# A change to a kernel

A Trainium2 kernel in Tile for eight cores. Each change is traced through the code before it is run; then its result is given, and at the end why.

## The reference

~~~python
import numpy as np
import jax
import jax.numpy as jnp
def _softmax(x, axis=-1):
    return jax.nn.softmax(x, axis=axis)
def _gelu(x):
    return jax.nn.gelu(x, approximate=True)
def _silu(x):
    return jax.nn.silu(x)
def _sigmoid(x):
    return jax.nn.sigmoid(x)
def _layernorm(x, axis=-1, eps=1e-05):
    m = jnp.mean(x, axis=axis, keepdims=True)
    v = jnp.var(x, axis=axis, keepdims=True)
    return (x - m) / jnp.sqrt(v + eps)
def _scatter_add(tgt, idx, src, axis=0):
    return tgt.at[idx].add(src)
def _segment_sum(src, seg, n):
    return jax.ops.segment_sum(src, seg, n)
kernel_name = 'mk_cond_seq_d1_seqx_r4_0f0baf'
def setup_float32(seed: int=0):
    np.random.seed(seed)
    _w = jnp.asarray
    def _rec_inputs():
        import jax
        import jax.numpy as jnp
        _rk = jax.random.key(0)
        x = -0.0003482 + 1 * jax.random.normal(jax.random.fold_in(_rk, 1), (2, 1024, 288), jnp.float32)
        _lenS = 1024 - jax.random.randint(jax.random.fold_in(_rk, 7), (2,), 0, max(1, 1024 // 4) + 1, jnp.int32)
        _lenS2 = 1024 - jax.random.randint(jax.random.fold_in(_rk, 8), (2,), 0, max(1, 1024 // 4) + 1, jnp.int32)
        cond_1152 = -0.00342701 + 1.00097 * jax.random.normal(jax.random.fold_in(_rk, 11), (2, 288), jnp.float32)
        return (x, cond_1152)
    x, cond_1152 = _rec_inputs()
    def _L0_cond_setup():
        import jax, jax.numpy as jnp
        import numpy as np
        B, T, D, H = (64, 64, 288, 16)
        HD = D // H
        EPS = 1e-06
        def _ln(x):
            mu = jnp.mean(x, axis=-1, keepdims=True)
            var = jnp.var(x, axis=-1, keepdims=True)
            return (x - mu) * jax.lax.rsqrt(var + EPS)
        def _modulate(x, shift, scale):
            return x * (1.0 + scale[:, None, :]) + shift[:, None, :]
        def _attn(x, Wq, Wk, Wv, Wp, bp):
            b, t, d = x.shape
            q = (x @ Wq).reshape(b, t, H, HD).transpose(0, 2, 1, 3)
            k = (x @ Wk).reshape(b, t, H, HD).transpose(0, 2, 1, 3)
            v = (x @ Wv).reshape(b, t, H, HD).transpose(0, 2, 1, 3)
            scores = jnp.einsum('bhqd,bhkd->bhqk', q, k) / np.sqrt(HD)
            mask = jnp.triu(jnp.ones((t, t), bool), k=1)
            scores = jnp.where(mask, -jnp.inf, scores)
            w = jax.nn.softmax(scores, axis=-1)
            ctx = jnp.einsum('bhqk,bhkd->bhqd', w, v).transpose(0, 2, 1, 3).reshape(b, t, d)
            return ctx @ Wp + bp
        def _mlp(x, W1, b1, W2, b2):
            return jax.nn.silu(x @ W1 + b1) @ W2 + b2
        key = jax.random.key(0)
        ks = jax.random.split(key, 12)
        s = lambda fan_in: 1.0 / np.sqrt(fan_in)
        return {'x': jax.random.normal(ks[0], (B, T, D), jnp.float32), 'c': jax.random.normal(ks[1], (B, D), jnp.float32), 'Wq': jax.random.normal(ks[2], (D, D), jnp.float32) * s(D), 'Wk': jax.random.normal(ks[3], (D, D), jnp.float32) * s(D), 'Wv': jax.random.normal(ks[4], (D, D), jnp.float32) * s(D), 'Wp': jax.random.normal(ks[5], (D, D), jnp.float32) * s(D), 'bp': jnp.zeros((D,), jnp.float32), 'W1': jax.random.normal(ks[6], (D, 4 * D), jnp.float32) * s(D), 'b1': jnp.zeros((4 * D,), jnp.float32), 'W2': jax.random.normal(ks[7], (4 * D, D), jnp.float32) * s(4 * D), 'b2': jnp.zeros((D,), jnp.float32), 'Wa': jax.random.normal(ks[8], (D, 6 * D), jnp.float32) * s(D), 'ba': jnp.zeros((6 * D,), jnp.float32)}
    _L0_cond_all = _L0_cond_setup()
    _L0_cond_in = {k: v for k, v in _L0_cond_all.items() if k in ('Wq', 'Wk', 'Wv', 'Wp', 'bp', 'W1', 'b1', 'W2', 'b2', 'Wa', 'ba')}
    del _L0_cond_all
    return {'x': x, 'cond_1152': cond_1152, 'L0_cond_Wq': _L0_cond_in['Wq'], 'L0_cond_Wk': _L0_cond_in['Wk'], 'L0_cond_Wv': _L0_cond_in['Wv'], 'L0_cond_Wp': _L0_cond_in['Wp'], 'L0_cond_bp': _L0_cond_in['bp'], 'L0_cond_W1': _L0_cond_in['W1'], 'L0_cond_b1': _L0_cond_in['b1'], 'L0_cond_W2': _L0_cond_in['W2'], 'L0_cond_b2': _L0_cond_in['b2'], 'L0_cond_Wa': _L0_cond_in['Wa'], 'L0_cond_ba': _L0_cond_in['ba']}
def reference_float32(x, cond_1152, L0_cond_Wq, L0_cond_Wk, L0_cond_Wv, L0_cond_Wp, L0_cond_bp, L0_cond_W1, L0_cond_b1, L0_cond_W2, L0_cond_b2, L0_cond_Wa, L0_cond_ba):
    import jax
    import jax.numpy as jnp
    def _L0_cond_ref(x, c, Wq, Wk, Wv, Wp, bp, W1, b1, W2, b2, Wa, ba):
        import jax, jax.numpy as jnp
        import numpy as np
        B, T, D, H = (64, 64, 288, 16)
        HD = D // H
        EPS = 1e-06
        def _ln(x):
            mu = jnp.mean(x, axis=-1, keepdims=True)
            var = jnp.var(x, axis=-1, keepdims=True)
            return (x - mu) * jax.lax.rsqrt(var + EPS)
        def _modulate(x, shift, scale):
            return x * (1.0 + scale[:, None, :]) + shift[:, None, :]
        def _attn(x, Wq, Wk, Wv, Wp, bp):
            b, t, d = x.shape
            q = (x @ Wq).reshape(b, t, H, HD).transpose(0, 2, 1, 3)
            k = (x @ Wk).reshape(b, t, H, HD).transpose(0, 2, 1, 3)
            v = (x @ Wv).reshape(b, t, H, HD).transpose(0, 2, 1, 3)
            scores = jnp.einsum('bhqd,bhkd->bhqk', q, k) / np.sqrt(HD)
            mask = jnp.triu(jnp.ones((t, t), bool), k=1)
            scores = jnp.where(mask, -jnp.inf, scores)
            w = jax.nn.softmax(scores, axis=-1)
            ctx = jnp.einsum('bhqk,bhkd->bhqd', w, v).transpose(0, 2, 1, 3).reshape(b, t, d)
            return ctx @ Wp + bp
        def _mlp(x, W1, b1, W2, b2):
            return jax.nn.silu(x @ W1 + b1) @ W2 + b2
        mod = jax.nn.silu(c) @ Wa + ba
        sh_msa, sc_msa, g_msa, sh_mlp, sc_mlp, g_mlp = jnp.split(mod, 6, axis=1)
        x = x + g_msa[:, None, :] * _attn(_modulate(_ln(x), sh_msa, sc_msa), Wq, Wk, Wv, Wp, bp)
        x = x + g_mlp[:, None, :] * _mlp(_modulate(_ln(x), sh_mlp, sc_mlp), W1, b1, W2, b2)
        return x
    x = _L0_cond_ref(x, cond_1152, L0_cond_Wq, L0_cond_Wk, L0_cond_Wv, L0_cond_Wp, L0_cond_bp, L0_cond_W1, L0_cond_b1, L0_cond_W2, L0_cond_b2, L0_cond_Wa, L0_cond_ba)
    return x
_drawn_inputs = setup_float32
def setup_float32(seed=0):
    import zlib
    import numpy as np
    out = dict(_drawn_inputs(seed))
    spreads = {'L0_cond_bp': (0.0, 0.1),
     'L0_cond_b1': (0.0, 0.1),
     'L0_cond_b2': (0.0, 0.1),
     'L0_cond_ba': (0.0, 0.1)}
    factors = {}
    for name, (base, spread) in spreads.items():
        noise = np.random.default_rng([zlib.crc32(name.encode()), seed]).standard_normal(out[name].shape)
        drawn = base * np.exp(spread * noise) if base else spread * noise
        out[name] = jnp.asarray(drawn.astype(out[name].dtype))
    for name, factor in factors.items():
        out[name] = (out[name] * factor).astype(out[name].dtype)
    return out
def setup_inputs():
    return {k: jnp.asarray(v).astype(jnp.bfloat16) for k, v in setup_float32(0).items()}
def reference(**inputs):
    out = reference_float32(**{k: v.astype(jnp.float32) for k, v in inputs.items()})
    return jax.tree.map(lambda v: v.astype(jnp.bfloat16), out)
~~~

## The kernel

This version passes the check below.

~~~python
from contextlib import ExitStack
import numpy as np
import ml_dtypes
import concourse.bass as bass
from concourse import mybir
from concourse.libnrt import (
    PhysicalAddress,
    get_dma_mask_from_physical,
    logical_to_physical_core_id,
)
BF = mybir.dt.bfloat16
F32 = mybir.dt.float32
ACT = mybir.ActivationFunctionType
ALU = mybir.AluOpType
POOL = mybir.EngineType.Pool
BRANCHING = [
    mybir.EngineType.PE,
    mybir.EngineType.Activation,
    mybir.EngineType.DVE,
    mybir.EngineType.Pool,
]
RL_MIN, RL_MAX = 1e-20, 1e25
T, D, H, HD, HID = 1024, 288, 16, 18, 1152
VW = HD + 1
NC3 = 3
CW = 96
EPS = 1e-6
SCALE = 1.0 / float(np.sqrt(HD))
GROUP = [list(range(8))]
def _diagonal_unit(m0, q0):
    unit = [(m0 + i, q0 + 32 * i, 32, 32 * i) for i in range(4)]
    off = 128
    for i in range(3):
        unit.append((m0 + i, q0 + 32 * i + 32, 96 - 32 * i, off))
        off += 96 - 32 * i
    return unit
UNITS = {
    "A": _diagonal_unit(0, 0),
    "B1": [(m, 128, 128, 128 * m) for m in range(4)],
    "B2": _diagonal_unit(4, 128),
}
UCOLS = {"A": 320, "B1": 512, "B2": 320}
def input_shard_spec():
    return {
        "x": ("core_a", None, None),
        "cond_1152": ("core_a", None),
    }
def _constants():
    ident = np.eye(128, dtype=np.float32)
    sel = np.zeros((128, 4), np.float32)
    for h in range(4):
        sel[32 * h + HD, h] = 1.0
    base = np.concatenate([ident, sel], axis=1).astype(ml_dtypes.bfloat16)
    p = np.arange(128)[:, None]
    c = np.arange(32)[None, :]
    masks = []
    for j in range(4):
        m = (4 * c + j >= 4 * (p % 32) + p // 32).astype(np.float32)
        masks.append(np.tile(m, (1, 4)))
    return base, np.stack(masks).astype(ml_dtypes.bfloat16)
def heads_view(w, off, n=4):
    a = w[:, off : off + 32]
    return bass.AP(a.tensor, a.offset, [a.ap[0], (HD, n), (1, 32)])
def kernel(tc, ins, outs):
    nc = tc.nc
    x = ins["x"]
    out = outs[0]
    base_np, masks_np = _constants()
    base_d = nc.inline_tensor(base_np, name="const_base")
    masks_d = nc.inline_tensor(masks_np, name="const_masks")
    W = lambda k: ins["L0_cond_" + k]
    with tc.sbuf_pool(name="sb", bufs=1) as sb, tc.sbuf_pool(
        name="wk", bufs=2
    ) as wk, tc.manual_schedule():
        front = ExitStack()
        ps_f = front.enter_context(tc.psum_pool(name="ps_f", bufs=8, reuse_waits="tile"))
        def fmisc(shape, dt, nm):
            return ps_f.tile(shape, dt, name=nm, tag="f")
        ccol = sb.tile([CW, NC3], BF, name="ccol")
        nc.scalar.dma_start(
            out=ccol[:], in_=ins["cond_1152"][0, :].rearrange("(c p) -> p c", p=CW)
        )
        base = sb.tile([128, 132], BF, name="base")
        nc.gpsimd.dma_start(out=base[:], in_=base_d[:, :])
        ident = base[:, 0:128]
        sel4 = base[:, 128:132]
        wa = sb.tile([CW + 1, NC3, 6 * D], BF, name="wa")
        wa_d = W("Wa").rearrange("(c p) n -> p c n", p=CW)
        pid = nc.sync.partition_id()
        j = pid % 4
        xin = sb.tile([128, 2, D], BF, name="xin")
        xr = x[0, :, :].rearrange("(i f) d -> i f d", f=4)
        nc.sync.dma_start(
            out=xin[:],
            in_=xr[:, bass.ds(j, 1), :].rearrange("(t p) o d -> p (t o) d", p=128),
        )
        nc.sync.dma_start(out=wa[0:CW, :, 0 : 2 * D], in_=wa_d[:, :, 0 : 2 * D])
        nc.scalar.dma_start(
            out=wa[CW : CW + 1, 2, :], in_=W("ba").rearrange("(o n) -> o n", o=1)
        )
        WPAD = NC3 * D + 16
        wqd = sb.tile([CW, WPAD], BF, name="wqd")
        wkd = sb.tile([CW, WPAD], BF, name="wkd")
        wv = sb.tile([CW, NC3, D], BF, name="wv")
        def load_qk(t, nm):
            nc.sync.dma_start(
                out=t[:, 0 : NC3 * D].rearrange("p (c n) -> p c n", c=NC3),
                in_=W(nm).rearrange("(c p) n -> p c n", p=CW),
            )
        load_qk(wkd, "Wk")
        nc.sync.dma_start(
            out=wa[0:CW, :, 3 * D : 5 * D], in_=wa_d[:, :, 3 * D : 5 * D]
        )
        nc.sync.dma_start(out=wv[:], in_=W("Wv").rearrange("(c p) n -> p c n", p=CW))
        load_qk(wqd, "Wq")
        for c0 in (2 * D, 5 * D):
            nc.sync.dma_start(out=wa[0:CW, :, c0 : c0 + D], in_=wa_d[:, :, c0 : c0 + D])
        mask = sb.tile([128, 4, 32], BF, name="mask")
        nc.sync.dma_start(
            out=mask[:].rearrange("p a b -> p (a b)"),
            in_=masks_d[bass.ds(j, 1), :, :].rearrange("o p c -> p (o c)"),
        )
        v_all = sb.tile([128, 8 * H * VW + 16], BF, name="v_all")
        nc.vector.memset(v_all[:, 8 * H * VW :], 0.0)
        zz = sb.tile([128, 512], BF, name="zz")
        nc.vector.memset(zz[:].bitcast(F32), 0.0)
        warm = sb.tile([128, 1], F32, name="warm")
        nc.vector.memset(warm[:], 0.0)
        nc.scalar.activation(warm[:], warm[:], ACT.Tanh)
        vl = sb.tile([128, 2, H, VW], BF, name="vl")
        nc.vector.memset(vl[:], 1.0)
        wp = sb.tile([128, 4, D], BF, name="wp")
        nc.vector.memset(wp[:].rearrange("p a b -> p (a b)").bitcast(F32), 0.0)
        nc.vector.memset(wkd[:, NC3 * D :], 0.0)
        nc.vector.memset(wqd[:, NC3 * D :], 0.0)
        scol = sb.tile([CW + 1, NC3], BF, name="scol")
        nc.vector.memset(scol[CW : CW + 1, :], 1.0)
        xmt = [sb.tile([CW + 1, NC3, 128], BF, name=f"xmt{q}") for q in range(2)]
        for q in range(2):
            nc.vector.memset(xmt[q][CW : CW + 1, 2, :], 1.0)
        neghalf = sb.tile([128, 2], F32, name="neghalf")
        nc.gpsimd.memset(neghalf[:], -0.5)
        wp_d = W("Wp").rearrange("(g h d) n -> h d g n", g=4, h=4, d=HD)
        for h in range(4):
            nc.sync.dma_start(out=wp[32 * h : 32 * h + HD, :, :], in_=wp_d[h])
        bpb = sb.tile([128, D], BF, name="bpb")
        b2b = sb.tile([128, D], BF, name="b2b")
        nc.sync.dma_start(
            out=bpb[:], in_=W("bp").rearrange("(o n) -> o n", o=1).broadcast_to([128, D])
        )
        nc.sync.dma_start(
            out=b2b[:], in_=W("b2").rearrange("(o n) -> o n", o=1).broadcast_to([128, D])
        )
        w2 = sb.tile([128, 9, D], BF, name="w2")
        w1 = sb.tile([CW + 1, NC3, HID], BF, name="w1")
        kt_all = sb.tile([128, 2, 2, 4, 2, 128], BF, name="kt_all")
        nc.gpsimd.memset(
            kt_all[:].rearrange("p a b c d e -> p (a b c d e)").bitcast(F32), 0.0
        )
        gath = [sb.tile([128, 2, 4, D], BF, name=f"gath{q}") for q in range(2)]
        note = sb.tile([16, 2, 8, 32], BF, name="note")
        ktl = sb.tile([128, 2, 2, 2, 128], BF, name="ktl")
        qt = sb.tile([128, 4, 256], BF, name="qt")
        ol = [sb.tile([128, D], BF, name=f"ol{q}") for q in range(2)]
        def kk(c):
            return CW + 1 if c == 2 else CW
        def ln_stats(src, n, nm):
            st = wk.tile([128, n, 6], F32, name="st" + nm)
            mv = wk.tile([128, n, 2], F32, name="mv" + nm)
            rs = wk.tile([128, n], F32, name="rs" + nm)
            for t in range(n):
                nc.vector.bn_stats(st[:, t, :], src[:, t, :])
            for t in range(n):
                nc.vector.bn_aggr(mv[:, t, :], st[:, t, :])
            nc.vector.tensor_scalar_add(rs[:], mv[:, :, 1], EPS)
            nc.gpsimd.tensor_tensor(rs[:], rs[:], neghalf[:, 0:n], ALU.pow)
            return mv, rs
        def ln_apply(src, n, dst, mv, rs):
            for t in range(n):
                nc.vector.tensor_scalar(
                    dst[:, t, :], src[:, t, :], mv[:, t, 0:1], rs[:, t : t + 1],
                    ALU.subtract, ALU.mult,
                )
        def transpose_chunk(src, n, c, alloc):
            pt = alloc([CW, n * 128], BF, f"pt{c}")
            for t in range(n):
                nc.tensor.transpose(
                    pt[:, t * 128 : (t + 1) * 128],
                    src[:, t, c * CW : (c + 1) * CW],
                    ident,
                )
            return pt
        def modulate(pt, dst, mod, c, act=True):
            sc = mod[:, 3 + c : 4 + c]
            sh = mod[:, c : c + 1]
            if c == 1 and act:
                nc.scalar.activation(
                    dst[0:CW, c, :], pt[:], ACT.Identity, bias=sh, scale=sc
                )
            else:
                nc.vector.tensor_scalar(
                    dst[0:CW, c, :], pt[:], sc, sh, ALU.mult, ALU.add
                )
        def mod_cols(dst, o0, n, nm, alloc):
            pt = alloc([CW, n], F32, nm)
            for o in range(n):
                for c in range(NC3):
                    nc.tensor.matmul(
                        pt[:, o : o + 1],
                        lhsT=wa[0 : kk(c), c, (o0 + o) * CW : (o0 + o + 1) * CW],
                        rhs=scol[0 : kk(c), c : c + 1],
                        start=(c == 0),
                        stop=(c == 2),
                    )
            return dst, pt
        def mod_evacuate(dst, pt):
            nc.vector.tensor_copy(out=dst[:, 0:3], in_=pt[:, 0:3])
            nc.vector.tensor_scalar_add(dst[:, 3:6], pt[:, 3:6], 1.0)
        def keep_warm(n, pz):
            for _ in range(n):
                nc.tensor.matmul(
                    pz[:], lhsT=zz[:, 0:128], rhs=zz[:], start=True, stop=True
                )
        for count in (3, 3, 2, 2):
            keep_warm(count, fmisc([128, 512], F32, "pz"))
        with tc.collective(
            replica_groups=GROUP,
            shared_outs=[kt_all[:], v_all[:], gath[0][:], gath[1][:], note[:]],
            sems=10,
        ) as cc:
            th0 = sb.tile([CW, NC3], F32, name="th0")
            nc.scalar.activation(th0[:], ccol[:], ACT.Tanh, scale=0.5)
            nc.vector.tensor_scalar(th0[:], th0[:], 1.0, 0.5, ALU.add, ALU.mult)
            nc.vector.tensor_mul(scol[0:CW, :], th0[:], ccol[:])
            sbc = sb.tile([CW + 1, NC3, 128], BF, name="sbc")
            nc.vector.tensor_copy(
                out=sbc[:], in_=scol[:].unsqueeze(2).to_broadcast([CW + 1, NC3, 128])
            )
            mod1 = sb.tile([CW, 6], F32, name="mod1")
            xh = sb.tile([128, 2, D], BF, name="xh")
            mv, rs = ln_stats(xin, 2, "a")
            wkp = sb.tile([CW, NC3, 4, 128], BF, name="wkp")
            wqp = sb.tile([CW, NC3, 4, 128], BF, name="wqp")
            def widen(dst, src):
                for c in range(NC3):
                    nc.vector.tensor_copy(
                        out=dst[:, c].rearrange("p g (h d) -> p (g h) d", d=32),
                        in_=heads_view(src, c * D, 16),
                    )
            widen(wkp, wkd)
            made = mod_cols(mod1, 0, 6, "pmod1", fmisc)
            ln_apply(xin, 2, xh, mv, rs)
            mod_evacuate(*made)
            keep_warm(3, fmisc([128, 512], F32, "pz"))
            xm = sb.tile([CW, NC3, 256], BF, name="xm")
            pts = [transpose_chunk(xh, 2, c, fmisc) for c in range(NC3)]
            for c in range(NC3):
                modulate(pts[c], xm, mod1, c)
            mod2 = sb.tile([CW, 6], F32, name="mod2")
            made = mod_cols(mod2, 9, 6, "pmod2", fmisc)
            def project(w, g, dst, act, alloc=fmisc):
                ps = alloc([128, 256], F32, "pp")
                if len(dst.shape) == 3:
                    ev = ps[:].rearrange("p (a b) -> p a b", a=2)
                else:
                    ev = ps[:]
                for c in range(NC3):
                    nc.tensor.matmul(
                        ps[:], lhsT=w[:, c, g], rhs=xm[:, c, :],
                        start=(c == 0), stop=(c == 2),
                    )
                if act:
                    nc.scalar.copy(out=dst, in_=ev)
                else:
                    nc.vector.tensor_copy(out=dst, in_=ev)
            for g in range(2):
                project(wkp, g, ktl[:, :, 0, g], g == 1)
            mod_evacuate(*made)
            widen(wqp, wqd)
            for t in range(2):
                pv = fmisc([128, D], F32, "pv")
                for c in range(NC3):
                    nc.tensor.matmul(
                        pv[:],
                        lhsT=xm[:, c, t * 128 : (t + 1) * 128],
                        rhs=wv[:, c, :],
                        start=(c == 0),
                        stop=(c == 2),
                    )
                dst = vl[:, t, :, 0:HD]
                srcv = pv[:].rearrange("p (h d) -> p h d", d=HD)
                if t == 0:
                    nc.vector.tensor_copy(out=dst, in_=srcv)
                else:
                    nc.scalar.copy(out=dst, in_=srcv)
            for g in range(2):
                project(wqp, g, qt[:, g], g % 2 == 1)
            for g in range(2):
                project(wkp, 2 + g, ktl[:, :, 1, g], True)
            def phys(arm, rank):
                return logical_to_physical_core_id(
                    arm.logical - arm.logical % 8 + rank, arm.node_id_4, trn_type="TRN2"
                )
            def send_peers(arm, sem, pieces):
                r = arm.logical % 8
                ranks = [(r & 4) | ((r + 1 + k) & 3) for k in range(4)]
                for rk in ranks:
                    ph = phys(arm, rk)
                    pa = PhysicalAddress.from_phys(ph, node_id=arm.node_id_4)
                    cc.remote_dma_fused(
                        [
                            bass.RemoteDMATransfer(
                                dma_engine_mask=get_dma_mask_from_physical(
                                    int(arm) % 128, ph
                                ),
                                pieces=[
                                    (
                                        [bass.Src(src)],
                                        [
                                            bass.Dst(
                                                dst, rid=pa.rid, pnc=pa.pnc,
                                                write_sem=sem.sem,
                                            )
                                        ],
                                    )
                                    for src, dst in pieces
                                ],
                            )
                        ],
                        local_sem=cc.sems[7],
                    )
            def k_pieces(me, half, gp):
                return [
                    (
                        ktl[32 * h : 32 * h + HD, half, gp].rearrange("p a b -> p (a b)"),
                        kt_all[32 * h : 32 * h + HD, half, gp, me].rearrange(
                            "p a b -> p (a b)"
                        ),
                    )
                    for h in range(4)
                ]
            def v_piece(me, m):
                return (
                    vl[32 * (m % 4) : 32 * (m % 4) + 32, m // 4].rearrange(
                        "p h d -> p (h d)"
                    ),
                    v_all[32 * me : 32 * me + 32, m * H * VW : (m + 1) * H * VW],
                )
            for arm in tc.SwitchCoreId([POOL], n=128):
                me = arm.logical % 4
                send_peers(arm, cc.sems[0], k_pieces(me, 0, 0))
                send_peers(arm, cc.sems[1], [v_piece(me, m) for m in range(4)])
                send_peers(arm, cc.sems[2], k_pieces(me, 0, 1))
                send_peers(arm, cc.sems[3], k_pieces(me, 1, 0) + k_pieces(me, 1, 1))
                send_peers(arm, cc.sems[4], [v_piece(me, m) for m in range(4, 8)])
            nc.gpsimd.dma_start(out=w2[:], in_=W("W2").rearrange("(c p) n -> p c n", p=128))
            nc.gpsimd.dma_start(out=w1[0:CW], in_=W("W1").rearrange("(c p) n -> p c n", p=CW))
            nc.gpsimd.dma_start(
                out=w1[CW : CW + 1, 2, :], in_=W("b1").rearrange("(o n) -> o n", o=1)
            )
            HALF = 4 * H * VW
            cc.wait_inc(cc.sems[0], 64, acquire=[kt_all[:, 0, 0]])
            cc.wait_inc(cc.sems[1], 64, acquire=[v_all[:, 0:HALF]])
            cc.wait_inc(cc.sems[2], 64, acquire=[kt_all[:, 0, 1]])
            cc.wait_inc(cc.sems[3], 64, acquire=[kt_all[:, 1]])
            cc.wait_inc(cc.sems[4], 64, acquire=[v_all[:, HALF:]])
            kt = sb.tile([128, 2, 2, 8, 4, 32], BF, name="kt")
            def reorder(gp, half):
                for g2 in range(2):
                    m0 = 4 * half
                    nc.vector.tensor_copy(
                        out=kt[:, gp, g2, m0 : m0 + 4].rearrange("p m j i -> p j m i"),
                        in_=kt_all[:, half, gp, :, g2].rearrange(
                            "p j (m i) -> p j m i", m=4
                        ),
                    )
            reorder(0, 0)
            front.close()
            attn = ExitStack()
            ps_s = attn.enter_context(
                tc.psum_pool(name="ps_s", bufs=3, reuse_waits="tile")
            )
            ps_c = attn.enter_context(
                tc.psum_pool(name="ps_c", bufs=1, reuse_waits="tile")
            )
            ps_m = attn.enter_context(
                tc.psum_pool(name="ps_m", bufs=1, reuse_waits="tile")
            )
            def misc(shape, dt, nm):
                return ps_m.tile(shape, dt, name=nm, tag="misc")
            def big(shape, dt, nm):
                return ps_s.tile(shape, dt, name=nm, tag="s")
            wps = sb.tile([128, 4, D], BF, name="wps")
            xb = sb.tile([128, 2, D], F32, name="xb")
            b2g = sb.tile([128, D], F32, name="b2g")
            w2s = sb.tile([128, 9, D], BF, name="w2s")
            gh = sb.tile([128, D], BF, name="gh")
            def gate(col, nm):
                pg = misc([128, D], F32, nm)
                for c in range(NC3):
                    nc.tensor.matmul(
                        pg[:],
                        lhsT=sbc[0 : kk(c), c, :],
                        rhs=wa[0 : kk(c), c, col : col + D],
                        start=(c == 0),
                        stop=(c == 2),
                    )
                return pg
            def gated_weights():
                p1 = gate(2 * D, "g_msa")
                yield
                g1 = sb.tile([128, D], BF, name="g1")
                nc.vector.tensor_copy(out=g1[:], in_=p1[:])
                bg = sb.tile([128, D], F32, name="bg")
                nc.gpsimd.tensor_mul(bg[:], g1[:], bpb[:])
                nc.gpsimd.tensor_add(
                    xb[:], xin[:], bg[:].unsqueeze(1).to_broadcast([128, 2, D])
                )
                cc.wait_inc(
                    cc.sems[7], 20 * 16, acquire_for_writing=[ktl[:], vl[:]],
                    block_collective=True,
                )
                nc.gpsimd.tensor_mul(
                    wps[:], wp[:], g1[:].unsqueeze(1).to_broadcast([128, 4, D])
                )
                yield
                p2 = gate(5 * D, "g_mlp")
                yield
                g2 = sb.tile([128, D], BF, name="g2")
                nc.vector.tensor_copy(out=g2[:], in_=p2[:])
                nc.gpsimd.tensor_scalar_mul(gh[:], g2[:], 0.5)
                nc.gpsimd.tensor_mul(b2g[:], g2[:], b2b[:])
                yield
            def scores(kind, g):
                s = [big([128, 2, 512], F32, f"s{i}") for i in range(2)]
                for m, q0, n, off in UNITS[kind]:
                    for h4 in range(4):
                        r0 = 32 * h4
                        nc.tensor.matmul(
                            s[h4 // 2][:, h4 % 2, off : off + n],
                            lhsT=kt[r0 : r0 + HD, g // 2, g % 2, m].rearrange(
                                "p j i -> p (j i)"
                            ),
                            rhs=qt[r0 : r0 + HD, g, q0 : q0 + n],
                            start=True,
                            stop=True,
                        )
                return s
            def expo(kind, s, p):
                ncol = UCOLS[kind]
                nc.scalar.activation(p[:, :, 0:ncol], s[:, :, 0:ncol], ACT.Exp, scale=SCALE)
            def causal(kind, p):
                if kind != "B1":
                    v = p[:, :, 0:128]
                    m_ = mask[:].rearrange("p a b -> p (a b)").unsqueeze(1)
                    nc.vector.tensor_mul(v, v, m_.to_broadcast([128, 4, 128]))
            def context(kind, g, p, ctx):
                for i, (m, q0, n, off) in enumerate(UNITS[kind]):
                    for h4 in range(4):
                        h = 4 * g + h4
                        c0 = g * 128 + q0 % 128
                        nc.tensor.matmul(
                            ctx[32 * h4 : 32 * h4 + 32, c0 : c0 + n],
                            lhsT=v_all[:, (m * H + h) * VW : (m * H + h) * VW + 32],
                            rhs=p[:, h4, off : off + n],
                            start=(i == 0 and kind != "B2"),
                            stop=False,
                            skip_group_check=True,
                            tile_position=(0, 32 * h4),
                        )
            def add_zeros(g, count, ctx):
                for _ in range(count):
                    nc.tensor.matmul(
                        ctx[0:32, g * 128 : g * 128 + 128],
                        lhsT=zz[:, 0:32],
                        rhs=zz[:, 0:128],
                        start=False,
                        stop=False,
                        skip_group_check=True,
                        tile_position=(0, 0),
                    )
            o_again = sb.tile([128, D], BF, name="o_again")
            ok = sb.tile([128, 32], BF, name="ok")
            flag = sb.tile([1, 1], mybir.dt.int32, name="flag")
            total = sb.tile([1, 1], F32, name="total")
            ones = sb.tile([128, 1], BF, name="ones")
            nc.gpsimd.memset(ones[:], 1.0)
            rl_all = sb.tile([128, 32], F32, name="rl_all")
            low = sb.tile([128, 32], BF, name="low")
            high = sb.tile([128, 32], BF, name="high")
            def check_sums():
                nc.gpsimd.tensor_scalar(low[:], rl_all[:], RL_MIN, None, ALU.is_ge)
                nc.gpsimd.tensor_scalar(high[:], rl_all[:], RL_MAX, None, ALU.is_le)
                nc.gpsimd.tensor_mul(ok[:], low[:], high[:])
            def normalize(parts, cn, ctx, alloc, first):
                gs = sum(parts, [])
                n = len(gs)
                cs = wk.tile([128, n, 128], BF, name="cs")
                for part in parts:
                    i, k = part[0] - gs[0], len(part)
                    nc.vector.tensor_copy(
                        out=cs[:, i : i + k].rearrange("p g q -> p (g q)"),
                        in_=ctx[:, part[0] * 128 : (part[0] + k) * 128],
                    )
                    yield
                pl = alloc([128, 4 * n], F32, "pl")
                for i in range(n):
                    nc.tensor.matmul(
                        pl[:, 4 * i : 4 * i + 4], lhsT=cs[:, i], rhs=sel4,
                        start=True, stop=True,
                    )
                yield
                rl = rl_all[:, first : first + 4 * n]
                nc.vector.reciprocal(rl, pl[:])
                rb = wk.tile([128, n, 4, 32], BF, name="rb")
                nc.vector.tensor_copy(
                    out=rb[:].rearrange("p n h r -> p (n h) r"),
                    in_=rl.unsqueeze(2).to_broadcast([128, 4 * n, 32]),
                )
                yield
                pb = alloc([128, n, 128], F32, "pb")
                for i in range(n):
                    nc.tensor.matmul(
                        pb[:, i], lhsT=rb[:, i].rearrange("p a b -> p (a b)"), rhs=ident,
                        start=True, stop=True,
                    )
                yield
                nc.vector.tensor_mul(cn[:, gs[0] : gs[0] + n, :], cs[:], pb[:])
                yield
            def tail_tiles(q):
                t = lambda nm, shape, dt: sb.tile(shape, dt, name=f"{nm}_{q}")
                return dict(
                    x1=t("x1", [128, 1, D], F32),
                    x2=t("x2", [128, 1, D], BF),
                    x1b=t("x1b", [128, D], F32),
                    u=t("u", [128, 9, 128], BF),
                    tt=[t(f"tt{k}", [128, 384], F32) for k in range(3)],
                )
            tiles_of = [tail_tiles(q) for q in range(2)]
            def tail(qb, cn, banks, again=False):
                po = banks("po", [128, D], F32)
                for g in range(3):
                    nc.tensor.matmul(
                        po[:], lhsT=cn[:, g, :], rhs=wps[:, g, :],
                        start=(g == 0), stop=False,
                    )
                if qb == 1:
                    yield
                nc.tensor.matmul(
                    po[:], lhsT=cn[:, 3, :], rhs=wps[:, 3, :], start=False, stop=True
                )
                yield
                x1, x2, x1b, u, tts = (
                    tiles_of[qb][nm] for nm in ("x1", "x2", "x1b", "u", "tt")
                )
                nc.vector.tensor_add(x1[:, 0, :], po[:], xb[:, qb, :])
                mv, rs = ln_stats(x1, 1, "m")
                nc.gpsimd.tensor_add(x1b[:], x1[:, 0, :], b2g[:])
                if qb == 0 and not again:
                    for c3 in range(3):
                        nc.gpsimd.tensor_mul(
                            w2s[:, 3 * c3 : 3 * c3 + 3],
                            w2[:, 3 * c3 : 3 * c3 + 3],
                            gh[:].unsqueeze(1).to_broadcast([128, 3, D]),
                        )
                yield
                ln_apply(x1, 1, x2, mv, rs)
                yield
                xm = xmt[qb]
                pts = banks("pt", [CW, NC3, 128], BF)
                for c in range(NC3):
                    transpose_chunk(x2, 1, c, lambda s_, d_, n_: pts[c])
                yield
                for c in range(NC3):
                    modulate(pts[c], xm, mod2, c, act=(qb == 1))
                yield
                def hidden(k):
                    ph = banks(f"ph{k}", [128, 384], F32)
                    for c in range(NC3):
                        for c3 in range(3):
                            c9 = 3 * k + c3
                            nc.tensor.matmul(
                                ph[:, c3 * 128 : (c3 + 1) * 128],
                                lhsT=w1[0 : kk(c), c, c9 * 128 : (c9 + 1) * 128],
                                rhs=xm[0 : kk(c), c, :],
                                start=(c == 0 and c3 == 0),
                                stop=(c == 2),
                                skip_group_check=True,
                            )
                    tt = tts[k]
                    nc.scalar.activation(tt[:], ph[:], ACT.Tanh, scale=0.5)
                    return ph, tt
                def gated(k, ph, tt):
                    nc.vector.scalar_tensor_tensor(
                        u[:, 3 * k : 3 * k + 3, :].rearrange("p a b -> p (a b)"),
                        tt[:],
                        1.0,
                        ph[:],
                        ALU.add,
                        ALU.mult,
                    )
                def project_down(c9s):
                    for c9 in c9s:
                        nc.tensor.matmul(
                            pw[:], lhsT=u[:, c9, :], rhs=w2s[:, c9, :],
                            start=(c9 == 0), stop=(c9 == 8),
                        )
                h0 = hidden(0)
                yield
                h1 = hidden(1)
                yield
                gated(0, *h0)
                yield
                if qb == 0:
                    gated(1, *h1)
                    yield
                h2 = hidden(2)
                if qb == 1:
                    gated(1, *h1)
                yield
                gated(2, *h2)
                yield
                pw = banks("pw", [128, D], F32)
                project_down(range(6))
                yield
                project_down(range(6, 9))
                yield
                if again:
                    nc.vector.tensor_add(o_again[:], pw[:], x1b[:])
                    nc.gpsimd.tensor_copy(out=ol[qb][:], in_=o_again[:])
                else:
                    nc.vector.tensor_add(ol[qb][:], pw[:], x1b[:])
                yield
            def recv(qb, b):
                return cc.sems[5 + qb if b == 0 else 8 + qb]
            def to_rank0(arm, dst, src, sem):
                ph = phys(arm, 0)
                pa = PhysicalAddress.from_phys(ph, node_id=arm.node_id_4)
                cc.remote_dma(
                    dst,
                    src,
                    remote_sem=sem,
                    pid=pa.pnc,
                    routing_id=pa.rid,
                    dma_engine_mask=get_dma_mask_from_physical(int(arm) % 128, ph),
                )
            def send_block(arm, qb):
                r = arm.logical % 8
                to_rank0(arm, gath[qb][:, r // 4, r % 4, :], ol[qb][:], recv(qb, r // 4))
            def announce(arm, qb):
                r = arm.logical % 8
                to_rank0(arm, note[:, qb, r], zz[0:16, 0:32], recv(1, r // 4))
            def store_block(qb):
                dst = out.rearrange("b (q p j) d -> q p b j d", q=2, p=128, j=4)[qb]
                for b in range(2):
                    nc.sync.dma_start(
                        out=dst[:, b].rearrange("p j d -> p (j d)"),
                        in_=gath[qb][:, b].rearrange("p j d -> p (j d)"),
                    )
            work = [("A", g) for g in range(4)]
            for g in range(4):
                work += [("B1", g), ("B2", g)]
            PAD = [0, 4, 8, 4, 0, 8, 8, 8, 8, 3, 0, 0]
            n = len(work)
            cn = [sb.tile([128, 4, 128], BF, name=f"cn{q}") for q in range(2)]
            def shared(nm, shape, dt):
                if nm == "ph1":
                    return big([128, 2, 512], dt, nm)[:, 0, 0:384]
                if nm == "pw":
                    return ps_c.tile(shape, dt, name=nm, tag="ctx")
                t = misc(shape, dt, nm)
                return [t[:, c] for c in range(NC3)] if nm == "pt" else t
            def idle(count, ps):
                for _ in range(count):
                    nc.tensor.matmul(
                        ps, lhsT=zz[:, 0:128], rhs=zz[:, 0:256], start=True, stop=True
                    )
            def begin(k):
                kind, g = work[k]
                p = wk.tile([128, 4, 512], BF, name="p", bufs=3)
                s = scores(kind, g)
                for i in range(2):
                    expo(kind, s[i], p[:, 2 * i : 2 * i + 2])
                return p
            ctx = [ps_c.tile([128, 512], F32, name="ctx_a", tag="ctx"), None]
            p_of = {0: begin(0)}
            project(wqp, 2, qt[:, 2], False, misc)
            gates_done = gated_weights()
            def mask_probs(k):
                causal(work[k][0], p_of[k])
            def attend(k):
                kind, g = work[k]
                qb = 0 if kind == "A" else 1
                if k == 4:
                    ctx[1] = ps_c.tile([128, 512], F32, name="ctx_b", tag="ctx")
                context(kind, g, p_of.pop(k), ctx[qb])
                add_zeros(g, PAD[k], ctx[qb])
            def advance(gen):
                try:
                    next(gen)
                    return True
                except StopIteration:
                    return False
            norm0 = normalize([[0, 1], [2, 3]], cn[0], ctx[0], misc, 0)
            tail0 = tail(0, cn[0], shared)
            on_pe = {5: norm0, 6: norm0, 7: tail0, 9: tail0}
            on_dve = {2: norm0, 4: norm0, 5: norm0, 6: norm0, 7: tail0, 8: tail0, 9: tail0}
            for k in range(n):
                if k + 1 < n:
                    p_of[k + 1] = begin(k + 1)
                if k > 0:
                    attend(k - 1)
                if k in on_pe:
                    next(on_pe[k])
                if k == 5:
                    add_zeros(0, 8, ctx[1])
                if k == 0:
                    reorder(1, 0)
                mask_probs(k)
                if k == 3:
                    reorder(0, 1)
                if k == 4:
                    reorder(1, 1)
                if k in on_dve:
                    next(on_dve[k])
                if k == 0:
                    project(wqp, 3, qt[:, 3], False, misc)
                    for _ in range(1):
                        nc.tensor.matmul(
                            ctx[0][:], lhsT=zz[:, 0:128], rhs=zz[:], start=True, stop=True
                        )
                if k in (1, 4):
                    advance(gates_done)
                    advance(gates_done)
            next(tail0)
            next(tail0)
            norm_b = normalize([[0, 1, 2]], cn[1], ctx[1], big, 16)
            norm_c = normalize([[3]], cn[1], ctx[1], big, 28)
            next(norm_b)
            next(tail0)
            attend(n - 1)
            next(norm_c)
            next(norm_b)
            next(norm_c)
            idle(4, ctx[1][:, 0:256])
            next(norm_b)
            next(norm_c)
            next(norm_b)
            next(norm_c)
            idle(3, ctx[1][:, 0:256])
            bank = [big([128, 2, 512], F32, f"last{i}") for i in range(3)]
            last_banks = {
                "po": bank[0][:, 0, 0:D],
                "pt": [
                    t_[0:CW, 0:64].bitcast(BF)
                    for t_ in (bank[0][:, 1], bank[1][:, 0], bank[2][:, 0])
                ],
                "pw": bank[1][:, 1, 0:D],
                "ph1": bank[0][:, 1, 0:384],
                "ph2": bank[2][:, 1, 0:384],
            }
            def last_bank(nm, shape, dt):
                return last_banks[nm] if nm in last_banks else misc(shape, dt, nm)
            allowed = sb.tile([128, 4, 128], BF, name="allowed")
            negative = sb.tile([128, 512], F32, name="negative")
            sm = sb.tile([128, 1024], F32, name="sm")
            top = sb.tile([128, 1], F32, name="top")
            pe = sb.tile([128, 1024], BF, name="pe")
            pet = sb.tile([128, 8, 128], BF, name="pet")
            rsum = sb.tile([128, 1], F32, name="rsum")
            o_all = sb.tile([128, 4, 4, 32], BF, name="o_all")
            def attention_again():
                nc.vector.memset(allowed[:], 0.0)
                nc.vector.memset(o_all[:], 0.0)
                for m in range(4):
                    nc.vector.tensor_copy(
                        out=allowed[:, m, 32 * m : 32 * m + 32], in_=mask[:, 0, :]
                    )
                    if m < 3:
                        nc.vector.memset(allowed[:, m, 32 * m + 32 :], 1.0)
                flip = bank[0][:, 0].bitcast(BF)[:, 0:512]
                for m in range(4):
                    nc.tensor.transpose(
                        flip[:, 128 * m : 128 * m + 128], allowed[:, m], ident
                    )
                nc.vector.tensor_scalar(
                    negative[:], flip, 1.0, 1e30, ALU.subtract, ALU.mult
                )
                for qb in range(2):
                    keys = 4 * (qb + 1)
                    for h in range(H):
                        g, h4 = h // 4, h % 4
                        r0 = 32 * h4
                        for half in range(qb + 1):
                            ps = bank[half][:, 0]
                            nc.tensor.matmul(
                                ps,
                                lhsT=qt[r0 : r0 + HD, g, 128 * qb : 128 * qb + 128],
                                rhs=kt[
                                    r0 : r0 + HD, g // 2, g % 2, 4 * half : 4 * half + 4
                                ].rearrange("p m j i -> p (m j i)"),
                                start=True,
                                stop=True,
                            )
                            dst = sm[:, 512 * half : 512 * half + 512]
                            if half == qb:
                                nc.vector.tensor_add(dst, ps, negative[:])
                            else:
                                nc.vector.tensor_copy(out=dst, in_=ps)
                        nc.vector.reduce_max(
                            top[:], sm[:, 0 : 128 * keys], axis=mybir.AxisListType.X
                        )
                        nc.vector.tensor_scalar_mul(top[:], top[:], -SCALE)
                        nc.scalar.activation(
                            pe[:, 0 : 128 * keys], sm[:, 0 : 128 * keys], ACT.Exp,
                            bias=top[:, 0:1], scale=SCALE,
                        )
                        pt = bank[2][:, 0].bitcast(BF)
                        for m in range(keys):
                            nc.tensor.transpose(
                                pt[:, 128 * m : 128 * m + 128],
                                pe[:, 128 * m : 128 * m + 128],
                                ident,
                            )
                        nc.vector.tensor_copy(
                            out=pet[:, 0:keys].rearrange("p m q -> p (m q)"),
                            in_=pt[:, 0 : 128 * keys],
                        )
                        pc = bank[1][:, 1, 0:VW]
                        for m in range(keys):
                            c0 = (m * H + h) * VW
                            nc.tensor.matmul(
                                pc, lhsT=pet[:, m], rhs=v_all[:, c0 : c0 + VW],
                                start=(m == 0), stop=(m == keys - 1),
                            )
                        nc.vector.reciprocal(rsum[:], pc[:, HD : HD + 1])
                        nc.vector.tensor_scalar_mul(
                            o_all[:, g, h4, 0:HD], pc[:, 0:HD], rsum[:, 0:1]
                        )
                    for g in range(4):
                        flip = bank[0][:, 1].bitcast(BF)[:, 0:128]
                        nc.tensor.transpose(
                            flip, o_all[:, g].rearrange("p h d -> p (h d)"), ident
                        )
                        nc.vector.tensor_copy(out=cn[qb][:, g], in_=flip)
                    redo_banks = dict(last_banks)
                    redo_banks["ph0"] = bank[2][:, 0, 0:384]
                    redo = tail(qb, cn[qb], lambda nm, shape, dt: redo_banks[nm], True)
                    while advance(redo):
                        pass
            last = tail(1, cn[1], last_bank)
            next(norm_b)
            next(last)
            next(norm_c)
            check_sums()
            next(last)
            next(tail0)
            next(tail0)
            count = bank[2][0:1, 0, 0:32]
            nc.tensor.matmul(count, lhsT=ones[:], rhs=ok[:], start=True, stop=True)
            next(last)
            nc.vector.reduce_sum(total[:], count, axis=mybir.AxisListType.X)
            next(tail0)
            nc.vector.tensor_scalar(flag[:], total[:], 128.0 * 32 - 0.5, None, ALU.is_gt)
            next(tail0)
            next(last)
            next(tail0)
            next(last)
            next(last)
            next(tail0)
            why = "a flag of 0 or 1 made above"
            plain_pool = nc.values_load(
                flag[0:1, 0:1], engines=[POOL], skip_runtime_bounds_check_because=why
            )
            for arm in tc.SwitchCoreId([POOL], n=128):
                with tc.If(plain_pool != 0):
                    announce(arm, 0)
                    send_block(arm, 0)
            while advance(last):
                pass
            plain = nc.values_load(
                flag[0:1, 0:1], engines=BRANCHING, skip_runtime_bounds_check_because=why
            )
            with tc.If(plain == 0):
                attention_again()
            for arm in tc.SwitchCoreId([POOL], n=128):
                with tc.If(plain_pool == 0):
                    announce(arm, 0)
                    send_block(arm, 0)
                announce(arm, 1)
                send_block(arm, 1)
                if arm.logical % 8 == 0:
                    cc.wait_inc(recv(0, 0), 4 * 16, acquire=[gath[0][:, 0]])
                    cc.wait_inc(recv(0, 1), 4 * 8, acquire=[gath[0][:, 1]])
                    cc.wait_inc(
                        recv(1, 0), 3 * 4 * 16, acquire=[gath[1][:, 0], note[:, :, 0:4]]
                    )
                    cc.wait_inc(
                        recv(1, 1), 3 * 4 * 8, acquire=[gath[1][:, 1], note[:, :, 4:8]]
                    )
            with tc.If(pid == 0):
                for qb in range(2):
                    store_block(qb)
            attn.close()
~~~

## The check

Each version is built for the chip and then run in the instruction-level simulator with its race detector on. The run must end, and the outputs must be finite and agree with the reference within bounds. A version can fail by a data race, a semaphore race, a deadlock, NaN or inf, wrong values, a read of memory that it has not written, or a refusal by the build. The simulator fills memory that was never written with NaN and refuses most reads of bytes that still belong to an earlier tile. Tile gives a tile its slot at its first write; tiles of one tag take their slots in the order in which the code first writes them, while other ready work may be reordered; a deadlock over slots is found when the kernel is built.

## Change 1, to the kernel above

~~~diff
--- before.py
+++ after.py
@@ -469,16 +469,20 @@
                             tile_position=(0, 32 * h4),
                         )
             def add_zeros(g, count, ctx):
-                for _ in range(count):
+                done = 0
+                while done < count:
+                    n = min(4 - g, count - done)
+                    c0 = g * 128
                     nc.tensor.matmul(
-                        ctx[0:32, g * 128 : g * 128 + 128],
+                        ctx[0:32, c0 : c0 + 128 * n],
                         lhsT=zz[:, 0:32],
-                        rhs=zz[:, 0:128],
+                        rhs=zz[:, 0 : 128 * n],
                         start=False,
                         stop=False,
                         skip_group_check=True,
                         tile_position=(0, 0),
                     )
+                    done += n
             o_again = sb.tile([128, D], BF, name="o_again")
             ok = sb.tile([128, 32], BF, name="ok")
             flag = sb.tile([1, 1], mybir.dt.int32, name="flag")
@@ -660,7 +664,7 @@
             work = [("A", g) for g in range(4)]
             for g in range(4):
                 work += [("B1", g), ("B2", g)]
-            PAD = [0, 4, 8, 4, 0, 8, 8, 8, 8, 3, 0, 0]
+            PAD = [0, 4, 8, 8, 0, 8, 8, 8, 8, 3, 0, 0]
             n = len(work)
             cn = [sb.tile([128, 4, 128], BF, name=f"cn{q}") for q in range(2)]
             def shared(nm, shape, dt):
@@ -693,6 +697,9 @@
                 qb = 0 if kind == "A" else 1
                 if k == 4:
                     ctx[1] = ps_c.tile([128, 512], F32, name="ctx_b", tag="ctx")
+                    nc.tensor.matmul(
+                        ctx[1][:], lhsT=zz[:, 0:128], rhs=zz[:], start=True, stop=True
+                    )
                 context(kind, g, p_of.pop(k), ctx[qb])
                 add_zeros(g, PAD[k], ctx[qb])
             def advance(gen):
~~~

### Trace

1. The hunks, in order.
 - `add_zeros`: the `for` becomes `while done < count`, with `n = min(4 - g, count - done)`. Each matmul now writes `ctx[0:32, c0 : c0 + 128 * n]` from `zz[:, 0 : 128 * n]`. It touches partitions 0-31 of the `ctx` bank and the columns of group g and possibly of later groups.
 - `PAD[3]` goes from 4 to 8, which affects the call with g = 3 on `ctx[0]`.
 - `attend`, k == 4: a new full-bank matmul into `ctx[1][:]`, `zz[:, 0:128]` by `zz[:]`, start and stop both True. It becomes the first write of `ctx_b`, tag "ctx", `bufs=1`.

2. Loop bounds and names. Group g runs 0 to 3, so `4 - g` is at least 1 and `done` always advances.
 - g=0, count 8: n=4, 4. g=1, count 4: 3, 1. g=1, count 8: 3, 3, 2.
 - g=2, count 8: 2, 2, 2, 2. g=2, count 3: 2, 1. g=3, count 8: eight of 1.
 - The furthest column is g*128 + 128*(4-g) = 512, the end of the bank. `zz` is [128, 512], so `rhs` stays inside it.
 - `n` and `c0` are assigned inside the function and are local, so the outer `n = len(work)` is untouched.

3. Operand legality. The widest output is 512 fp32, 2 KiB, which is exactly one bank, and the moving operand is 512 columns, the stated maximum. Output partitions 0-31 agree with `tile_position=(0, 0)`. `zz` is filled by `nc.vector.memset(zz[:].bitcast(F32), 0.0)` long before, over all 512 bf16 columns. The new matmul in `attend` has the same shape as the one already run on `ctx[0][:]` at k == 0.

4. Question: do the zeros put into later groups' columns damage what those groups accumulate? The Trainium skill's PSUM page says that a first matmul clears the written-bits over the whole 2 KiB bank in the quadrants it writes, and that a later matmul without the flag adds where the bit is set and overwrites where it is clear.
 - `ctx_a`, attend(1), g=1: `start=(i == 0 and kind != "B2")` clears quadrant 0's bits across the bank. The seven A units then write columns 128-255. `add_zeros(1, 4)` adds 0 on 128-255, while on 256-511 the bits are clear, so it stores 0 and sets the bits.
 - attend(2), g=2: unit 0 with start=True clears quadrant 0 again. Units 1 to 3 then find clear bits on columns 288-383 and overwrite, and units 4 to 6 accumulate. The leftover zeros and set bits are gone before any of this.
 - attend(3), g=3 does the same for columns 384-511. Even under a narrower clear, the sum would start from stored zeros. The values hold either way.

5. Question: can zeros reach an earlier group's finished columns, whose bits a later start has cleared? There they would overwrite a result. `c0 = g * 128` is the lowest column written, and the loop only extends to the right. At attend(1) columns 0-127 have cleared bits but are not written; at attend(2) columns 0-255 are not written. Finished groups are therefore left alone.

6. `ctx_b` in the same way.
 - attend(4), at loop k=5: the new matmul stores zeros everywhere and sets all bits. B1 g0 unit 0 writes columns 0-127 in each quadrant with start=True, clearing the bank's bits there; units 1 to 3 accumulate. `PAD[4]` is 0.
 - Then `add_zeros(0, 8, ctx[1])` issues two matmuls over columns 0-511: +0 on 0-127, stored 0 beyond.
 - attend(5), B2 g0, has no start and finds the bits of 0-127 still set, so it accumulates onto B1's sum. `PAD[5]`=8 gives two more wide matmuls.
 - attend(6), B1 g1, starts anew; its add of 3, 3, 2 covers 128-511; attend(7), B2 g1, accumulates with its bits set. No start falls between B1 and B2 of one group.
 - attend(9), B2 g2, is followed by zeros on 256-511 and 256-383; attend(10), B1 g3, restarts on 384-511; attend(11) accumulates. Every group ends intact.

7. Question: is any unwritten PSUM taken as an addend? For `ctx_a`, the matmul at k == 0 over `ctx[0][:]` precedes attend(0), so every column holds 0 before the wide writes. For `ctx_b`, columns 128-511 would have been unwritten when the first wide add came; the new matmul over `ctx[1][:]` is issued before `context(...)` and covers all 128 partitions and 512 columns. No NaN can enter there.

8. The slot. `ps_c` has one slot for "ctx", so the new matmul needs `ctx_a` finished. The readers of `ctx_a` are the two copies of `norm0`: columns 0-255 at k=2 and 256-511 at k=4, by `on_dve`. Its last writer is attend(3), at k=4, before that second copy. All of these are written ahead of attend(4) at k=5. The same condition formerly held for `context`'s first matmul, at the same point of the PE queue, so no new cross-engine edge exists. The DVE copy at k=4 depends on attend(3) and on nothing behind attend(4). No cycle arises. `pw` takes the slot much later, after `idle(3, ctx[1][:, 0:256])`, and is unmoved.

9. Question: does a wider PE write race with a VectorE read of the bank? The copy of columns 0-255 at k=2 reads after attend(1), and attend(2) already wrote the same bank from PE, so the ordering by bank was already required; Tile makes those waits for two engines on one bank. The wide writes at attend(2) cover 256-511 and do not alter the bytes copied at k=2. `norm_b` copies 0-383 after the loop, when the remaining writers are attend(11) and `idle`, neither changed.

10. PE against PE. The matmuls run in program order, and their writes land in issue order. All these writes use row position 0 with the full 128 contraction rows, so the different-row-tile hazard does not arise. `add_zeros` and the `context` matmuls for h4 = 1 to 3 lie in separate quadrants.

11. `PAD[3]` = 8 adds four more zero matmuls on columns 384-511 before the k=4 copy; the bits there are set, so they add 0. `add_zeros` carries `skip_group_check=True`. The new full-bank group opens and closes itself before `context` begins.

12. Weighing: the riskiest access is the wide zero write into later groups' columns. It is closed by the per-group `start=(i == 0 and kind != "B2")` together with the rightward-only range, and the unwritten columns of `ctx_b` are closed by the new matmul over `ctx[1][:]`. No fault was found; the forecast is a pass.

Verdict before the run: it passes the check (chance of passing: 93 in 100).

### Result

The version passed the check.

## Why change 1 passed

A near version produced NaN or inf:

~~~text
concourse.bass_interp.WorkerFailure: Worker process crashed during simulation: 1 (exit code 1), 2 (exit code 1), 3 (exit code 1), 4 (exit code 1), 6 (exit code 1)
Worker 1 raised bass_rust.NonfiniteError: rl_all_2904 has 8192 nonfinite elements, 12.5%
(The other workers' errors are in this exception's `raised`, and on stderr.)
~~~

From that version to this one:

~~~diff
--- before.py
+++ after.py
@@ -472,6 +472,6 @@
                 done = 0
                 while done < count:
-                    n = 4 if count - done >= 4 else 1
-                    c0 = 0 if n == 4 else g * 128
+                    n = min(4 - g, count - done)
+                    c0 = g * 128
                     nc.tensor.matmul(
                         ctx[0:32, c0 : c0 + 128 * n],
~~~

The easiest break is a zero write landing on a group that is already finished. In `context`, each A or B1 group begins with `start=(i == 0 and kind != "B2")`. The Trainium skill's PSUM page gives the deciding rule: that start clears the written-bits of the whole 2 KiB bank in the quadrants written. A later matmul without it overwrites where the bit is clear. Columns left of the current group then hold finished sums with clear bits, and adding zero there erases them.

`c0 = g * 128` with `n = min(4 - g, count - done)` writes only the current and later groups. A later group begins with its own start, so zeros stored there do no harm. For `ctx_b`, the added matmul over `ctx[1][:]` writes all 512 columns first.

The near version used `c0 = 0` whenever four or more were left. After g=1 this zeroed g=0 in partitions 0-31 before the first copy. After g=3 it zeroed g=2 before the second. The sum row of `h4` = 0 became 0 in both groups, and `nc.vector.reciprocal(rl, pl[:])` gave inf in 2 of `norm0`'s 16 columns. That is the message's 12.5% on `rl_all`; its count of 8192 is those 2 columns times 128 partitions times the 32 repeats of the read `rl.unsqueeze(2).to_broadcast([128, 4 * n, 32])`.

The trace in hindsight. The forecast was right. Step 5 decided it: it asked whether zeros reach "an earlier group's finished columns, whose bits a later start has cleared" and closed it with `c0 = g * 128`, which is exactly the line that the near version lacked. Steps 4 and 6 correctly covered the later groups, and step 7 the unwritten columns of `ctx_b`. The recounts hold: 3 and 1 for g=1 with count 4; 3, 3, 2 for g=1 with count 8; end column 512. Two clauses are too strong, though their conclusions stand. In step 4 the start of unit 0 clears the set bits but not the leftover zeros, which stay as data on columns 288-383 until units 1 to 3 overwrite them. In step 7 columns 0-255 of `ctx_a` already hold sums, not 0, at the first wide write. The pass settles the slot question of step 8 at the build and the ordering question of step 9 in the simulator; a chip run is not run.

To carry over. When accumulate-with-zero matmuls in a shared PSUM bank are widened, list the columns whose written-bits an intervening start has cleared, since zeros overwrite there; check that they hold no finished sums, and that every newly covered column whose bit no start has cleared was written first.
